# A change to a kernel

A Trainium2 kernel in raw Bass. Each change is traced through the code before it is run; then its result is given, and at the end why.

## The inputs

The reference program's inputs, by name, type and shape:

~~~text
L0_attn_a_x: float32 [4, 512, 128]
L0_attn_a_in_proj_w: float32 [256, 128]
L0_attn_a_conv_w: float32 [128, 8]
L0_attn_a_conv_b: float32 [128]
L0_attn_a_x_proj_w: float32 [40, 128]
L0_attn_a_dt_proj_w: float32 [128, 8]
L0_attn_a_dt_proj_b: float32 [128]
L0_attn_a_A_log: float32 [128, 16]
L0_attn_a_D_param: float32 [128]
L0_attn_a_out_proj_w: float32 [128, 128]
L0_attn_a_ln1_g: float32 [128]
L0_attn_a_ln1_b: float32 [128]
L0_attn_a_ln2_g: float32 [128]
L0_attn_a_ln2_b: float32 [128]
L0_attn_a_w1: float32 [512, 128]
L0_attn_a_b1: float32 [512]
L0_attn_a_w2: float32 [128, 512]
L0_attn_a_b2: float32 [128]
L0_attn_b_ln1_g: float32 [128]
L0_attn_b_ln1_b: float32 [128]
L0_attn_b_Wqkv: float32 [128, 384]
L0_attn_b_bqkv: float32 [384]
L0_attn_b_Wo: float32 [128, 128]
L0_attn_b_bo: float32 [128]
L0_attn_b_ln2_g: float32 [128]
L0_attn_b_ln2_b: float32 [128]
L0_attn_b_W1: float32 [128, 512]
L0_attn_b_b1: float32 [512]
L0_attn_b_W2: float32 [512, 128]
L0_attn_b_b2: float32 [128]
L0_ffn_gate_w: float32 [128, 24]
L0_ffn_gate_b: float32 [24]
L0_ffn_w1: float32 [24, 128, 512]
L0_ffn_b1: float32 [24, 512]
L0_ffn_w2: float32 [24, 512, 128]
L0_ffn_b2: float32 [24, 128]
~~~

## The kernel

This version passes the check below. Parts that the changes do not touch are left out, as marked.

~~~python
from contextlib import ExitStack
import numpy as np
import concourse.bass as bass
from concourse import mybir
P = 128
D = 128
NB = 4
T = 512
TT = T // P
NT = NB * TT
NS = 16
NCONV = 8
RANK = 8
FF = 512
FB = FF // P
NE = 24
# ... lines 17 to 19 left out
NH = 16
HD = 8
# ... lines 22 to 32 left out
LEAD = 4
# ... lines 34 to 40 left out
AX_X = mybir.AxisListType.X
class Core:
    def __init__(self, nc, ctx, io, out):
        self.nc, self.ctx, self.io, self.out = nc, ctx, io, out
        self.bank = ctx.enter_context(nc.psum_tensor("bank", [P, 8, T], F32))
# ... lines 46 to 49 left out
        self.ident = self.sb("ident", [P, P])
        self.identb = self.sb("identb", [P, P], BF16)
# ... lines 52 to 66 left out
        self.apart = self.sem("apart")
        self.identb_set = self.sem("identb_set")
    def sb(self, name, shape, dt=F32, ctx=None):
        return (ctx or self.ctx).enter_context(self.nc.sbuf_tensor(name, shape, dt))
    def sem(self, name, ctx=None):
        return (ctx or self.ctx).enter_context(self.nc.semaphore(name))
    def tiles(self, k):
        return self.bank[:, k, :].rearrange("p (t n) -> p t n", n=P)
class Stage:
    def __init__(self, core, tag):
        self.core, self.tag, self.ctx = core, tag, ExitStack()
        self.leading, self.sems = [], []
    def sb(self, name, shape, dt=F32):
        return self.core.sb(f"{self.tag}_{name}", shape, dt, self.ctx)
    def sem(self, name):
        s = self.core.sem(f"{self.tag}_{name}", self.ctx)
        self.sems.append(s)
        return s
# ... lines 85 to 106 left out
        self.st, self.tag = st, tag
    def sb(self, name, shape, dt=F32):
        return self.st.sb(f"{self.tag}_{name}", shape, dt)
    def sem(self, name):
        return self.st.sem(f"{self.tag}_{name}")
# ... lines 112 to 114 left out
    def __init__(self, st, name, of=None):
# ... lines 116 to 121 left out
        self.shift = st.sb(name + "_shift", [P, NT])
# ... lines 123 to 126 left out
        self.shift_ready = st.sem(name + "_shift_ready")
# ... lines 128 to 130 left out
def norm_stats(v, ln, src, b):
    tiles = range(b * TT, b * TT + TT)
# ... lines 133 to 162 left out
def keep_busy(pe, core, f, n, ident=None):
# ... lines 164 to 166 left out
def combine(v, core, added, b, layer):
    tiles = range(b * TT, b * TT + TT)
# ... lines 169 to 175 left out
class Experts:
    def __init__(self, core, st, layer, ln_in, room, banks=(2, 3)):
        self.core, self.layer, self.ln_in = core, layer, ln_in
        self.T_BANK, self.R_BANK = banks
        st = self.st = st.part(f"e{layer}")
        sb, sem, lead = st.sb, st.sem, st.lead
# ... lines 182 to 187 left out
        self.partition = sb("partition", [P, 1])
        self.offset = sb("offset", [SLOT_TILES, 3])
        self.spare = sb("spare", [P, SLOT_TILES])
        self.ones = sb("ones", [SLOT_TILES, P])
# ... lines 192 to 226 left out
        self.turned, self.xT_ready, self.score_ready, self.score_biased = \
# ... lines 228 to 252 left out
    def load_tables(self, sp):
        e, io = self, self.core.io
        sp.dma_start(e.gate_w[:], io["gate_w"]).then_inc(e.gate_in, 16)
        sp.dma_start(e.gate_b[:], io["gate_b"].partition_broadcast(P)).then_inc(e.gate_in, 16)
        for dst, name in ((e.iota_e, "iota_e"), (e.base_e, "base_e")):
            sp.dma_start(dst[:], io[name].partition_broadcast(P)).then_inc(e.tables_in, 16)
        for dst, name in ((e.below, "below"), (e.onesb, "onesb"), (e.spare, "spare"), (e.partition, "partition"),
                          (e.offset, "offset"), (e.ones, "ones")):
# ... lines 261 to 266 left out
        e, core = self, self.core
        sp.wait_ge(core.sent, 16 * TOPK * NT * e.layer)
        sp.wait_ge(e.first_row_ready, 1)
        def step(j, q, loop=False):
# ... lines 271 to 290 left out
    def send(self, g, b, k, tiles=range(TT)):
# ... lines 292 to 304 left out
        e, core = self, self.core
# ... lines 306 to 318 left out
        e, core = self, self.core
# ... lines 320 to 324 left out
        def step(j, q, loop=False):
# ... lines 326 to 382 left out
        e, core, X, XF = self, self.core, self.core.X, self.core.XN
        bank, layer = core.bank, e.layer
        v.wait_ge(e.counted_up, 1)
        number = e.partition[0:SLOT_TILES, :]
        count = bank[0:SLOT_TILES, 6, 0:NE]
# ... lines 388 to 455 left out
        e, core = self, self.core
# ... lines 457 to 464 left out
    def grade(self, pe, b):
        e, core = self, self.core
        pe.wait_ge(e.xT_ready, LEAD + b + 1)
        pe.wait_ge(e.place_ready, LEAD + b)
        for t in range(TT):
            mm = pe.matmul(core.bank[:, e.R_BANK, t * NE:t * NE + NE], e.xT[:, b % 2, t * P:t * P + P], e.gate_w[:],
                           start=True, stop=True)
        mm.then_inc(e.score_ready, 1)
    def rank(self, pe, b):
# ... lines 474 to 478 left out
        for t in range(1, TT):
            pe.matmul(out[:, t * NE:], e.onesb[:], flat(e.memberb[:, p, 0:TT - t, :]), start=False, stop=False,
                      skip_group_check=True)
# ... lines 482 to 487 left out
    def tensor(self, pe):
        e, core = self, self.core
        bank = core.bank
# ... lines 491 to 502 left out
        def step(j, q):
            if e.has(j, 0, False):
                pe.wait_ge(core.slot_in[q], e.gathered + (j // AHEAD) * 16 + 16)
                pe.wait_ge(e.xsT_ready, LEAD + j - 1)
                pe.transpose(core.tiles(q % 2)[:, 0, :], e.xs[:, q, 0:D], core.ident[:]).then_inc(e.slot_turned, 1)
            if e.has(j, 1, False):
# ... lines 509 to 512 left out
                for f in range(FB):
                    mm = pe.matmul(core.tiles(2 + mp)[:, f, :], e.w1b[:, (q + 3) % 4, f * P:f * P + P],
                                   e.xsT[:, mp, :], start=True, stop=True)
                mm.then_inc(e.mm1_done, 1)
            if e.has(j, 2, False):
# ... lines 518 to 521 left out
                for f in range(FB):
                    mm = pe.matmul(core.tiles(4 + mp)[:, 0, :], e.hid[:, mp, f * P:f * P + P],
                                   core.w2all[:, bass.ds(x, 1), f, :].rearrange("p a n -> p (a n)"), start=(f == 0), stop=(f == FB - 1))
                mm.then_inc(e.mm2_done, 1)
        for j in range(SLOT_TILES + 2):
            step(j, j % AHEAD)
def mamba(core, st):
    nc, io, bank, X = core.nc, core.io, core.bank, core.X
# ... lines 530 to 537 left out
    w1 = st.sb("w1", [P, FF])
    b1 = st.sb("b1", [P, FB])
# ... lines 540 to 569 left out
    YZ = DX
# ... lines 571 to 578 left out
    a_exp, a_ready = st.sem("a_exp"), st.sem("a_ready")
# ... lines 580 to 599 left out
    with nc.Block() as block:
        W_LOADS = 11
        @block.sync
        def _(sp):
            def load_x(b):
                sp.dma_start(X[:, b * TT:b * TT + TT, :], io["x"][b].rearrange("(t p) d -> p t d", p=P)).then_inc(x_in[b], 16)
            load_x(0)
            sp.dma_start(core.ident[:], io["ident"]).then_inc(core.consts_in, 16)
            load_x(1)
            sp.dma_start(vec[:], io["vec_a"]).then_inc(vec_in, 16)
            sp.dma_start(convw[:], io["conv_w"]).then_inc(vec_in, 16)
            sp.dma_start(win[:], io["in_proj_t"]).then_inc(win_in, 16)
            load_x(2)
            load_x(3)
            sp.dma_start(pick_s[:], io["pick"]).then_inc(pick_in, 16)
            sp.dma_start(a_neg[:], io["a_log"]).then_inc(alog_in, 16)
            sp.dma_start(wx[:, 0:RANK], io["x_proj_t"][:, 0:RANK]).then_inc(w_in, 16)
            for r in range(3):
                sp.dma_start(wx[:, RANK + 32 * r:RANK + 32 * r + 32],
                             io["x_proj_t"][:, RANK:RANK + 32]).then_inc(w_in, 16)
            sp.dma_start(wdt[:], io["dt_proj_t"]).then_inc(w_in, 16)
            sp.dma_start(wout[:], io["out_proj_t"]).then_inc(w_in, 16)
            sp.dma_start(w1[:], io["a_w1_t"]).then_inc(w_in, 16)
            sp.dma_start(b1[:], io["a_b1_t"]).then_inc(w_in, 16)
            sp.dma_start(w2[:], io["a_w2_t"].rearrange("(f p) n -> p f n", p=P)).then_inc(w_in, 16)
            sp.dma_start(b2[:], io["a_b2"].partition_broadcast(P)).then_inc(w_in, 16)
            sp.dma_start(core.identb[:], io["identb"]).then_inc(w_in, 16)
            for x in range(0, NE, LOAD_EXPERTS):
                sp.dma_start(core.w1all[:, x:x + LOAD_EXPERTS, :],
                             io["e_w1"][x:x + LOAD_EXPERTS].rearrange("e d f -> d e f")).then_inc(core.experts_in, 16)
# ... lines 630 to 634 left out
            for x in range(ZERO_LOADS):
                rows = core.xrows[x * REGION:min(x * REGION + REGION, XROWS), :]
                n = rows.shape[0] // P // ZERO_ROWS
                sp.dma_start(rows.rearrange("(p a r) d -> p a (r d)", p=P, r=ZERO_ROWS),
                             nothing[:].unsqueeze(1).to_broadcast([P, n, ZERO_ROWS * ROW])).then_inc(core.zeroed, 16)
# ... lines 640 to 643 left out
        def _(g):
# ... lines 645 to 653 left out
            for k in range(NB * NS):
                if on_pool(k + 2):
                    g.wait_ge(b_copied, pool_drives(k + 3))
                    g.tensor_tensor(dbx[3], dbx[3], DX[:, (k + 2) // NS, :],
                                    ALU.mult).then_inc(pool_dbx_ready, 1)
# ... lines 659 to 661 left out
                g.tensor_tensor(hc[:, k % 4, :], h[:, k % 2, :], c_sb[:, k % 2, :], ALU.mult).then_inc(hc_ready, 1)
# ... lines 663 to 665 left out
            g.wait_ge(w_in, 16 * W_LOADS)
# ... lines 667 to 699 left out
        def _(act):
# ... lines 701 to 703 left out
            def turned(b):
# ... lines 705 to 736 left out
            act.wait_ge(w_in, 16 * W_LOADS)
# ... lines 738 to 747 left out
            act.wait_ge(a_ready, 1)
# ... lines 749 to 764 left out
            def bend(b):
                act.wait_ge(ffn_ready, LEAD + b - 1)
                for f in range(FB):
                    act.wait_ge(h1_ready, LEAD + FB * b + f + 1)
                    act.activation(hT[b % 2][:, f, :], bank[:, 4 + f, :], ACT.Relu,
                                   bias=b1[:, f:f + 1]).then_inc(h1_relu, 1)
# ... lines 771 to 784 left out
        def _(v):
# ... lines 786 to 793 left out
            for j in range(PE_TAPS):
                v.tensor_scalar(taps[:, j, :], core.ident[:], convw[:, j:j + 1], None, ALU.mult).then_inc(taps_ready, 1)
            v.tensor_scalar(dskip[:], core.ident[:], vec[:, DSKIP:DSKIP + 1], None, ALU.mult).then_inc(taps_ready, 1)
# ... lines 797 to 811 left out
            def split(b):
# ... lines 813 to 817 left out
                v.tensor_tensor(rest[:], bank[0:96, 3, :], BC[:, b, :], ALU.subtract).then_inc(split_step, 1)
# ... lines 819 to 822 left out
                v.tensor_tensor(BC[64:96, b, :], rest[64:96, :], mid[64:96, :], ALU.subtract).then_inc(bc_split, 1)
# ... lines 824 to 828 left out
            v.tensor_copy(pick[:], pick_s[:].unsqueeze(2).to_broadcast([96, 32, P])).then_inc(pick_ready, 1)
# ... lines 830 to 837 left out
            v.tensor_scalar(a_neg[:], a_neg[:], -1.0, None, ALU.mult).then_inc(a_ready, 1)
# ... lines 839 to 842 left out
            v.scalar_tensor_tensor(out=EXPV, in0=DX[:], scalar=1.0, in1=EXPV,
                                   op0=ALU.subtract, op1=ALU.subtract).then_inc(delta_step, 1)
            v.wait_ge(delta_step, 1)
            v.wait_ge(relu_ready, LEAD + NB)
            v.tensor_tensor(RELU, RELU, EXPV, ALU.subtract).then_inc(delta_step, 1)
# ... lines 848 to 852 left out
            v.tensor_tensor(DX[:], DELTA[:], XC[:], ALU.mult).then_inc(dx_ready, 1)
            v.wait_ge(dx_ready, 1)
            def drive(k):
                v.wait_ge(b_ready, LEAD + k + 1)
                v.wait_ge(h_ready, LEAD + k - 3)
                v.tensor_tensor(dbx[k % 4], bank[:, 4 + k % 2, :], DX[:, k // NS, :], ALU.mult).then_inc(dbx_ready, 1)
            def scan(k):
# ... lines 860 to 865 left out
                v.tensor_tensor_scan(h[:, k % 2, :], decay[:, k % 2, :], dbx[k % 4],
                                     0.0, ALU.mult, ALU.add).then_inc(h_ready, 1)
            def gate(b):
                v.wait_ge(hc_summed, LEAD + NS * b + NS)
                v.tensor_tensor(YZ[:, b, :], bank[:, b % 2, :], SZ[:, b, :], ALU.mult).then_inc(yz_ready, 1)
# ... lines 871 to 920 left out
        def _(pe):
# ... lines 922 to 933 left out
            def convolve(b):
                pe.wait_ge(xpad_ready, LEAD + b + 1)
                pe.wait_ge(late_done, LEAD + b - 1)
                for j in range(PE_TAPS):
                    mm = pe.matmul(bank[:, b % 2, :], taps[:, j, :], xpad[b % 2][:, j:j + T],
                                   start=(j == 0), stop=(j == PE_TAPS - 1))
                mm.then_inc(conv_ready, 1)
# ... lines 941 to 961 left out
            pe.wait_ge(w_in, 16 * W_LOADS)
# ... lines 963 to 1005 left out
            for b in range(NB):
                pe.wait_ge(yz_ready, b + 1)
                for t in range(TT):
                    mm = pe.matmul(core.tiles(4 + b)[:, t, :], YZ[:, b, t * P:t * P + P], wout[:], start=True, stop=True)
                mm.then_inc(proj_ready, 1)
# ... lines 1011 to 1024 left out
            def feed_forward(b, tiles=range(TT)):
# ... lines 1026 to 1028 left out
                for t in tiles:
                    for f in range(FB):
                        mm = pe.matmul(core.tiles(p)[:, t, :], hT[p][:, f, t * P:t * P + P], w2[:, f, :],
                                       start=(f == 0), stop=(f == FB - 1))
                if TT - 1 in tiles:
                    mm.then_inc(ffn_ready, 1)
# ... lines 1035 to 1062 left out
def attention(core, st):
    nc, io, bank, X = core.nc, core.io, core.bank, core.X
    UNITS = NB * NH // 4
    ROWS = 6 * HD
# ... lines 1067 to 1079 left out
    wo = st.sb("wo", [P, D])
    bo, b2 = st.sb("bo", [P, D]), st.sb("b2", [P, D])
    w1, b1 = st.sb("w1", [P, FF]), st.sb("b1", [P, FB])
    w2 = st.sb("w2", [P, FB, D])
    hide = st.sb("hide", [P, 2, 2, P], BF16)
# ... lines 1085 to 1088 left out
    turned = st.sb("turned", [P, 2, T])
    uT = [turned[:, p, :] for p in range(2)]
    front = st.sb("front", [P, 5 * T])
    qk = front[:, 3 * T:].rearrange("p (x n) -> p x n", n=T)
    tabs = st.sb("tabs", [P, NE * D])
    hT = [core.work[:, NB * p:NB * p + NB, :] for p in range(2)]
# ... lines 1095 to 1105 stand in the diff
    token_major = lambda x: x.rearrange("p b (t d) -> p (b t) d", d=D)
    oT = turned[:, 0, :]
    rsum = st.sb("rsum", [P, TT, 4])
    XA = V
    spaces = [tabs[:, 0:4 * T].bitcast(BF16).rearrange("p (s n) -> p s n", n=T), hT[0][:].rearrange("p f n -> p (f n)").bitcast(BF16)
              .rearrange("p (s n) -> p s n", n=T)]
    QS, KS = ([spaces[q // 2][:, 4 * (q % 2) + 2 * x:4 * (q % 2) + 2 * x + 2, :] for q in range(4)] for x in range(2))
    parts = [front[:, 0:3 * T].bitcast(BF16).rearrange("p (i n) -> p i n", n=T), hT[0][:].rearrange("p f n -> p (f n)").bitcast(BF16)
# ... lines 1114 to 1120 stand in the diff
    un_turned, uT_ready, q_ready, k_ready = map(st.lead, ("un_turned", "uT_ready", "q_ready", "k_ready"))
    qk_ready, rot_ready, v_ready, v_kept = map(st.lead, ("qk_ready", "rot_ready", "v_ready", "v_kept"))
# ... lines 1123 to 1129 stand in the diff
    shift_hi, shift_ready = st.lead("shift_hi"), st.lead("shift_ready")
    shift_turned, low_ready = st.lead("shift_turned"), st.lead("low_ready")
    av_done = [st.lead(f"av_done{n}") for n in range(3)]
    oT_ready, oT_turned, rsum_ready, a_ready = map(st.lead, ("oT_ready", "oT_turned", "rsum_ready", "a_ready"))
    at_turned, aT_ready, proj_ready, xa_ready, xa_added = map(st.sem, ("at_turned", "aT_ready", "proj_ready", "xa_ready", "xa_added"))
    xa_turned, xaT_ready, h1_ready, h1_gelu = map(st.lead, ("xa_turned", "xaT_ready", "h1_ready", "h1_gelu"))
    ffn_ready, x_done, bias_added = st.lead("ffn_ready"), st.lead("x_done"), st.sem("bias_added")
    part_copied, rest_ready = [st.sem(f"part_copied{n}") for n in range(2)], st.sem("rest_ready")
# ... lines 1138 to 1144 stand in the diff
    pair_of = lambda u, n: (ROUNDS[len(PEAKS) * u + n], ROUNDS[len(PEAKS) * u + n] + 1)
    group = lambda a, n=ROWS: slice(64 * a, 64 * a + n)
    scores_of = lambda q, k: FIRST + 2 * ((q + k) % 2)
    def sweep(eng, prepare, step):
        prepare()
        for q in range(4):
            step(q, 0, q, 2, first=(q == 0))
        with eng.Fori(1, UNITS // 4 - 1) as i:
            for q in range(4):
                step(i * 4 + q, i, q, 2)
        for q in range(4):
# ... lines 1156 to 1162 stand in the diff
    room = dict(scratch=spare, w1b=spare, rows1=front[:, 0:NT * ROW], xT=turn_odd[:].rearrange("p a n -> p (a n)"), b2all=tabs[:],
                xs=v_tiles[:, 0:AHEAD * ROW], hid=v_tiles[:, AHEAD * ROW:], ysb=plain[:, 0:4 * D], xsT=plain[:, 4 * D:6 * D])
# ... lines 1165 to 1169 left out
    A_BANK, P_BANK, X_BANK = (0, 0, 0, 1), (1, 1, 1, 1), (0, 1, 0, 1)
    with nc.Block() as block:
        @block.sync
        def _(sp):
            for dst, name in ((vec, "vec_b"), (wqkv, "wqkv")):
                sp.dma_start(dst[:], io[name]).then_inc(qkv_in, 16)
# ... lines 1176 to 1183 stand in the diff
            sp.dma_start(w2[:], io["b_w2"].rearrange("(f p) n -> p f n", p=P)).then_inc(w_in, 16)
            e.load_tables(sp)
            placed = stacks.rearrange("x b h (d r) n -> x (b h d) r n", d=HD)
            def keep(b, p):
                for x, runs in ((0, Q_PARTS), (1, K_PARTS)):
                    sp.wait_ge(part_ready[x], b + 1)
                    r = 0
                    for run in runs:
                        n, i = len(run), 3 * x + run[0]
                        src = parts[p][:, i:i + n, :] if run[0] < run[-1] else parts[p][:, i, :].unsqueeze(1).to_broadcast([P, n, T])
# ... lines 1194 to 1196 left out
            def load(u, q):
                for x, S in ((0, QS), (1, KS)):
                    src = flat[x, bass.ds(u * 4, 4)].rearrange("(a s) r n -> a r s n", a=2)
                    for a in range(2):
                        sp.dma_start(S[q][64 * a:64 * a + ROWS, :, :], src[a]).then_inc(unit_in[q], 16)
# ... lines 1202 to 1209 stand in the diff
            for x in range(2):
                for p in range(2):
# ... lines 1212 to 1222 stand in the diff
        @block.gpsimd
        def _(g):
            def times_cos(b):
# ... lines 1226 to 1228 left out
                for x in range(2):
                    g.wait_ge(rope_ready, LEAD + 2 * b + x - 3)
                    g.tensor_tensor(side[b % 2][:, x, :], qk[:, x, :], cos[:], ALU.mult).then_inc(cos_ready, 1)
# ... lines 1232 to 1240 left out
            norm_pool(g, core, ln_0, 1)
            times_cos(3)
# ... lines 1243 to 1249 stand in the diff
                g.memset(va[p][:, :, :, HD:HD + 1], 1.0).then_inc(va_set, 1)
            g.wait_ge(va_set, 4)
            g.wait_ge(v_kept, LEAD + NB)
            def values(u, p):
                tile0, col0 = u // 4 * TT, u % 4 * 32
                apart(g, core)
                bias = bv[:, bass.ds(col0, 32)].rearrange("p (h d) -> p h d", d=HD).unsqueeze(1).to_broadcast([P, TT, 4, HD])
# ... lines 1257 to 1259 left out
            def add_bias(b):
                for B, bias in ((XB, bo), (X, b2)):
                    t = slice(b * TT, b * TT + TT)
                    g.tensor_tensor(B[:, t, :], B[:, t, :], bias[:].unsqueeze(1).to_broadcast([P, TT, D]), ALU.add)\
# ... lines 1264 to 1266 left out
            g.wait_ge(w_in, 16 * W_LOADS)
# ... lines 1268 to 1297 left out
            g.wait_ge(av_done[2], LEAD + UNITS - 2)
# ... lines 1299 to 1332 left out
        def _(act):
# ... lines 1334 to 1356 left out
            def keep_v(b):
                act.wait_ge(v_ready, LEAD + b + 1)
                act.activation(V[:, b * TT:b * TT + TT, :], core.tiles(6), ACT.Identity).then_inc(v_kept, 1)
# ... lines 1360 to 1387 left out
            def keep_shift(u, p):
                act.wait_ge(shift_turned, LEAD + u + 1)
                act.activation(low[p][:], low_turned, ACT.Identity).then_inc(low_ready, 1)
            def keep_output(u):
                act.wait_ge(av_done[2], LEAD + u + 1)
                act.wait_ge(oT_turned, LEAD + u)
                act.activation(oT[:], bank[:, 7, :], ACT.Identity).then_inc(oT_ready, 1)
# ... lines 1395 to 1401 left out
            def prepare():
                keep_shift(0, 0)
            def step(u, i, q, more, first=False):
                for k in range(STEPS):
                    act.wait_ge(scored, LEAD + STEPS * u + k + 1)
# ... lines 1407 to 1420 stand in the diff
            act.wait_ge(w_in, 16 * W_LOADS)
            def bend(b):
                act.wait_ge(ffn_ready, LEAD + b - 1)
                for f in range(FB):
                    act.wait_ge(h1_ready, LEAD + FB * b + f + 1)
                    act.activation(hT[b % 2][:, f, :], bank[:, H_BANK[f], :], ACT.Gelu,
                                   bias=b1[:, f:f + 1]).then_inc(h1_gelu, 1)
# ... lines 1428 to 1439 left out
        def _(v):
# ... lines 1441 to 1444 left out
            def times_sin(b):
                for x in range(2):
# ... lines 1447 to 1449 left out
                    v.tensor_tensor(turnedqk[b % 2][:, x, :], core.bank[:, ROT[x], :], sin[:], ALU.mult).then_inc(sin_ready, 1)
# ... lines 1451 to 1456 left out
            def take_first(b):
                for x in range(2):
                    t = turnedqk[b % 2][:, x, :]
                    v.wait_ge(part_copied[0], 2 * b + x + 1)
                    v.tensor_tensor(t, t, part[b % 2][x][0], ALU.subtract).then_inc(rest_ready, 1)
            def take_second(b):
                for x in range(2):
# ... lines 1464 to 1477 stand in the diff
            v.wait_ge(rope_in, 16 * 3)
            times_sin(0)
# ... lines 1480 to 1483 left out
                rotate(b)
                take_second(b - 1)
# ... lines 1486 to 1516 stand in the diff
                                .rearrange("p t (h d) -> p t h d", d=HD), o[:, :, :, 0:HD],
                                rsum[:].unsqueeze(3).to_broadcast([P, TT, 4, HD]), ALU.mult).then_inc(a_ready, 1)
            def add_skip(b):
# ... lines 1520 to 1523 left out
                v.tensor_tensor(XA[:, t, :], core.tiles(P_BANK[b]), XB[:, t, :], ALU.add).then_inc(xa_ready, 1)
# ... lines 1525 to 1527 left out
            def scale_xa(b):
                v.wait_ge(ln_2.mean_var_ready, b * TT + TT)
                v.wait_ge(ln_2.rstd_ready, b + 1)
                for t in range(TT):
                    i = b * TT + t
                    v.tensor_scalar(UN2[b][:, t, :], XA[:, i, :], ln_2.mv[:, i, 0:1], ln_2.rs[:, i:i + 1],
# ... lines 1534 to 1546 stand in the diff
                if more == 0:
# ... lines 1548 to 1555 stand in the diff
                    scale_xa(0)
# ... lines 1557 to 1564 stand in the diff
            def finish(b):
                v.wait_ge(xa_added, b + 1)
                v.wait_ge(ffn_ready, LEAD + b + 1)
                v.tensor_tensor(X[:, b * TT:b * TT + TT, :], X[:, b * TT:b * TT + TT, :], core.tiles(b % 2),
# ... lines 1569 to 1589 left out
        def _(pe):
# ... lines 1591 to 1598 left out
            for b in range(NB):
# ... lines 1600 to 1606 left out
                for t in range(TT):
                    mm = pe.matmul(core.tiles(6)[:, t, :], uT[b % 2][:, t * P:t * P + P], wqkv[:, 2 * D:],
                                   start=True, stop=True)
                mm.then_inc(v_ready, 1)
# ... lines 1611 to 1614 left out
                for x in range(2):
                    pe.wait_ge(sin_ready, LEAD + 2 * b + x - 1)
                    pe.wait_ge(qk_ready, LEAD + 2 * b + x + 1)
# ... lines 1618 to 1627 stand in the diff
                    for h in range(2):
# ... lines 1629 to 1652 stand in the diff
                first_peaks(0, 0)
                pe.wait_ge(qk_ready, LEAD + 2 * NB)
                pe.wait_ge(sin_ready, LEAD + 2 * NB)
                pe.wait_ge(v_kept, LEAD + NB)
                for n in range(1, len(PEAKS)):
                    first_peaks(0, n)
                    keep_busy(pe, core, 7, 1, core.identb)
                pe.wait_ge(unit_in[1], 64)
                first_peaks(1, 0)
                turn_shift(0, 0)
                for n in range(1, len(PEAKS)):
                    first_peaks(1, n)
                    if n < 3:
                        keep_busy(pe, core, 7, 1, core.identb)
# ... lines 1667 to 1677 stand in the diff
                pe.wait_ge(exp_ready, LEAD + STEPS * u + k - 1)
                if k < 2:
                    mm = score(q, f, k, 0, 0)
                elif k < 4:
                    score(q, f, k - 2, 3, 0)
                    mm = score(q, f, k - 2, 1, P)
                else:
                    score(q, f, 0, 2, 0)
                    mm = score(q, f, 1, 2, 2 * P)
                mm.then_inc(scored, 1)
            def outputs(p, kt):
                w = T - kt * P
                for j in range(4):
                    a, s = j // 2, j % 2
                    k, col = ((s, 0), (2 + s, P), (4, 2 * P * s), (2 + s, 0))[kt]
                    mm = pe.matmul(bank[32 * j:32 * j + 32, 7, kt * P:], va[p][:, kt, j, :], prob[k][:, a, col:col + w],
                                   start=(kt == 0), stop=(kt == 2), skip_group_check=True)
                return mm
            def last_outputs(u, p):
                pe.wait_ge(cleared, LEAD + STEPS * u + 5)
                outputs(p, 2).then_inc(av_done[2], 1)
# ... lines 1699 to 1705 stand in the diff
                    pe.wait_ge(peak_read, LEAD + NP * UNITS)
                pe.wait_ge(a_ready, LEAD + 4 * b + 4)
                pe.wait_ge(aT_ready, b)
                for t in range(TT):
                    tr = pe.transpose(core.tiles(A_BANK[b])[:, t, :], A[:, b * TT + t, :], core.ident[:])
                tr.then_inc(at_turned, 1)
            def project_a(b):
                pe.wait_ge(aT_ready, b + 1)
                pe.wait_ge(xa_ready, b)
                for t in range(TT):
                    mm = pe.matmul(core.tiles(P_BANK[b])[:, t, :], aT[b][:, t * P:t * P + P], wo[:], start=True, stop=True)
                mm.then_inc(proj_ready, 1)
            def turn_xa(b):
# ... lines 1719 to 1722 left out
                for t in range(TT):
                    tr = pe.transpose(core.tiles(X_BANK[b])[:, t, :], UN2[b][:, t, :], core.ident[:])
# ... lines 1725 to 1771 stand in the diff
                for f in range(FB):
                    pe.wait_ge(h1_gelu, LEAD + FB * b + f - FB + 1)
                    pe.matmul(bank[:, H_BANK[f], :], w1[:, f * P:f * P + P], row(UT, b),
                              start=True, stop=True).then_inc(h1_ready, 1)
            def feed_forward(b, tiles=range(TT)):
# ... lines 1777 to 1779 left out
                for t in tiles:
                    for f in range(FB):
                        mm = pe.matmul(core.tiles(p)[:, t, :], hT[p][:, f, t * P:t * P + P], w2[:, f, :],
                                       start=(f == 0), stop=(f == FB - 1))
                if TT - 1 in tiles:
                    mm.then_inc(ffn_ready, 1)
            early, late = range(TT // 2), range(TT // 2, TT)
            last_outputs(UNITS - 1, 1)
            hidden(0)
            pe.wait_ge(a_ready, LEAD + UNITS - 1)
# ... lines 1790 to 1818 left out
def build(nc, io, out):
    with ExitStack() as ctx:
        core = Core(nc, ctx, io, out)
        st = Stage(core, "m")
# ... lines 1823 to 1825 left out
        st = Stage(core, "t")
        with st.ctx:
            attention(core, st)
def constants():
    bf16 = mybir.dt.np(BF16)
    line = lambda x: np.ascontiguousarray(x, dtype=np.float32).reshape(-1)
    tile = np.arange(SLOT_TILES)
    inverse = (np.float32(1.0) / np.float32(10000.0) ** (np.arange(0, HD, 2, dtype=np.float32) / np.float32(HD))).astype(np.float32)
    angle = np.tile(np.arange(T, dtype=np.float32)[None, :] * np.tile(inverse, 2)[:, None], (NH, 1))
    swap = np.zeros((HD, HD), np.float32)
    for d in range(HD // 2):
        swap[d + HD // 2, d] = -1.0
# ... lines 1838 to 1851 stand in the diff
                numbers=(P * np.arange(TOPK * NT)[None, :] + np.arange(P)[:, None]).astype(np.float32),
                partition=np.arange(P, dtype=np.float32)[:, None],
                spare=(P * (TOPK * NT + np.arange(SLOT_TILES))[None, :] + np.arange(P)[:, None]).astype(np.float32),
                below=np.triu(np.ones((P, P)), 1).astype(bf16),
                onesb=np.ones((P, P), bf16))
def layout(i):
    a = {k: np.asarray(v) for k, v in i.items()}
    A, B, E = "L0_attn_a_", "L0_attn_b_", "L0_ffn_"
    col = lambda x: x.reshape(-1, P).T
    return dict(
        x=a[A + "x"], in_proj_t=a[A + "in_proj_w"].T, conv_w=a[A + "conv_w"],
        vec_a=np.stack([a[A + n] for n in ("ln1_g", "ln1_b", "conv_b", "dt_proj_b", "D_param", "ln2_g", "ln2_b")], 1),
        x_proj_t=a[A + "x_proj_w"].T, dt_proj_t=a[A + "dt_proj_w"].T, a_log=a[A + "A_log"],
        out_proj_t=a[A + "out_proj_w"].T, a_w1_t=a[A + "w1"].T, a_b1_t=col(a[A + "b1"]),
        a_w2_t=a[A + "w2"].T, a_b2=a[A + "b2"],
        vec_b=np.stack([a[B + n] for n in ("ln1_g", "ln1_b", "ln2_g", "ln2_b")] +
                       [a[B + "bqkv"][0:D], a[B + "bqkv"][D:2 * D]], 1),
        wqkv=a[B + "Wqkv"], bv=a[B + "bqkv"][2 * D:], wo=a[B + "Wo"], bo=a[B + "bo"],
        b_w1=a[B + "W1"], b_b1_t=col(a[B + "b1"]), b_w2=a[B + "W2"], b_b2=a[B + "b2"],
# ... lines 1871 to 1873 left out
def kernel(**inputs):
# ... lines 1875 to 1878 left out
    io = {k: nc.dram_tensor(f"in_{k}", v.shape, mybir.dt.from_np(v.dtype), kind="ExternalInput").ap()
# ... lines 1880 to 1884 left out
~~~

## The check

Each version is built for the chip and then run in the instruction-level simulator with its race detector on. The run must end, and the outputs must be finite and agree with the reference within bounds. A version can fail by a data race, a semaphore race, a deadlock, NaN or inf, wrong values, a read of memory that it has not written, or a refusal by the build. The simulator fills memory that was never written with NaN and refuses most reads of bytes that still belong to an earlier tile. The race detector takes semaphore waits and drains, with what follows from them, as order. Queue order serves between TensorE's matmuls and transposes, except in the row-tile case below; on another engine it does not order a compute instruction's write after an earlier compute instruction's read, whatever the distance. It also counts as data races, when nothing orders them, two engines on one PSUM bank and 32-partition quadrant, reads included; two matmuls from different row tiles of one tiling mode into one bank and quadrant; and two Pool instructions in which different Q7 cores both read or both write the same 16 partitions, the cores being counted from each operand's start partition. A wait on an engine's compute instruction covers its earlier compute instructions. Most reads of SBUF or PSUM bytes last written under another tensor's name are refused, padding included.

## Change 1, to the kernel above

~~~diff
--- before.py
+++ after.py
@@ -1095,11 +1095,11 @@
     ropes = A[:].rearrange("p (b t) d -> p b (t d)", t=TT)
     side, turnedqk = ([x[:, 2 * i:2 * i + 2, :] for x in (ropes, hT[1])] for i in range(2))
     va = [tabs[:, (4 + p) * T:(5 + p) * T].rearrange("p (t h c) -> p t h c", h=4, c=32) for p in range(2)]
-    peak = [st.sb(f"peak{p}", [P, TT, 2, 2]) for p in range(2)]
-    shift = [st.sb(f"shift{p}", [P, TT, 2, 64], BF16) for p in range(2)]
-    low = [turned[:, 1, p * T // 2:(p + 1) * T // 2].bitcast(BF16) for p in range(2)]
-    low_turned = bank[:, 6, 0:T // 2].bitcast(BF16)
-    spread = st.sb("spread", [P, 4, P], BF16)
+    peak = [st.sb(f"peak{p}", [P, 2, 2, TT]) for p in range(2)]
+    shift = [st.sb(f"shift{p}", [P, 2, 2, 2, TT], BF16) for p in range(2)]
+    SHIFTS = 8 * TT
+    low = [st.sb(f"low{p}", [SHIFTS, P], BF16) for p in range(2)]
+    low_turned = bank[0:SHIFTS, 6, T - P // 2:].bitcast(BF16)
     UN = core.UN
     un_halves = UN[:].rearrange("p t d -> p (t d)").rearrange("p (k a n) -> p k a n", k=2, a=2)
     prob = [un_halves[:, 0], un_halves[:, 1], hT[1][:, 0:2, :], hT[1][:, 2:4, :], turn_odd[:]]
@@ -1114,7 +1114,7 @@
              .rearrange("p (i n) -> p i n", n=T)]
     part = [[[parts[p][:, 3 * x + i, :] for i in range(3)] for x in range(2)] for p in range(2)]
     qkv_in, rope_in, w_in = st.sem("qkv_in"), st.sem("rope_in"), st.sem("w_in")
-    low_set, va_set = st.sem("low_set"), st.sem("va_set")
+    va_set = st.sem("va_set")
     ln_0, ln_2, ln_next = (Norm(st, n) for n in ("ln_0", "ln_2", "ln_next"))
     ln_1 = Norm(st, "ln_1", of=ln_0)
     added = [st.sem("first_added"), st.sem("second_added")]
@@ -1123,7 +1123,8 @@
     cos_ready, sin_ready, rope_ready = map(st.lead, ("cos_ready", "sin_ready", "rope_ready"))
     part_ready = [st.sem(f"part_ready{x}") for x in range(2)]
     part_out = [[st.sem(f"part_out{x}_{p}") for p in range(2)] for x in range(2)]
-    unit_in = [st.sem(f"unit_in{q}") for q in range(4)]
+    unit_in, shift_in = ([st.sem(f"{n}{q}") for q in range(4)] for n in ("unit_in", "shift_in"))
+    ends_in = st.sem("ends_in")
     va_ready = st.lead("va_ready")
     peak_scored, peak_read = st.lead("peak_scored"), st.lead("peak_read")
     scored, exp_ready, cleared = map(st.lead, ("scored", "exp_ready", "cleared"))
@@ -1138,7 +1139,11 @@
     PEAKS = [(3, (0,)), (3, (1,)), (2, (0,)), (2, (1,)), (1, (0, 1)), (0, (0, 1))]
     NP = 2 * len(PEAKS)
     STEPS = 5
-    ACROSS, FIRST, LAST = (0, 1), 2, 4
+    FIRST, LAST = 2, 4
+    HALVES = ((0, 1), (0, 0), (2, 0), (1, 1), (1, 0), (2, 1), (4, 0), (4, 1), (3, 0), (5, 1), (5, 0), (3, 1))
+    home = lambda n, a: 6 if n in (2, 3) else a
+    homes = [home(*x) for x in HALVES]
+    freed_by = lambda i: max(j for j in range(i - NP, i) if homes[j] == homes[i])
     ROUNDS = (0, 2, 4, 0, 2, 4, 0, 2, 4, 2, 4, 0)
     read_before = lambda r: max([i + 1 for i in range(r) if ROUNDS[i] == ROUNDS[r]], default=0)
     read_of = lambda f: max(i + 1 for i in range(len(ROUNDS)) if ROUNDS[i] == f)
@@ -1156,7 +1161,7 @@
             step(UNITS - 4 + q, UNITS // 4 - 1, q, min(2, 3 - q))
     def after(i, q, n):
         return i + (q + n) // 4, (q + n) % 4
-    W_LOADS = 8
+    W_LOADS = 7
     UT = A[:].rearrange("p (b t) d -> p b (t d)", t=TT)
     plain = A[:].rearrange("p t d -> p (t d)")
     spare = UN[:].rearrange("p t d -> p (t d)")
@@ -1176,8 +1181,7 @@
             sp.dma_start(bv[:], io["bv"].partition_broadcast(P)).then_inc(qkv_in, 16)
             for dst, name in ((rot, "rot"), (cos, "cos"), (sin, "sin")):
                 sp.dma_start(dst[:], io[name]).then_inc(rope_in, 16)
-            for dst, name in ((hide, "hide"), (spread, "spread"),
-                              (wo, "wo"), (w1, "b_w1"), (b1, "b_b1_t")):
+            for dst, name in ((hide, "hide"), (wo, "wo"), (w1, "b_w1"), (b1, "b_b1_t")):
                 sp.dma_start(dst[:], io[name]).then_inc(w_in, 16)
             for dst, name in ((bo, "bo"), (b2, "b_b2")):
                 sp.dma_start(dst[:], io[name].partition_broadcast(P)).then_inc(w_in, 16)
@@ -1202,8 +1206,20 @@
             keep(0, 0)
             for x in range(2):
                 sp.wait_ge(part_out[x][0], 16 * PLACED)
+            def load_ends(q):
+                for a in range(2):
+                    sp.dma_start(KS[q][64 * a + ROWS:64 * a + ROWS + 2, :, :], io["ends"]).then_inc(ends_in, 16)
+            def load_shift(u, q):
+                sp.wait_ge(low_ready, LEAD + u + 1)
+                for a in range(2):
+                    for h in range(2):
+                        r = 64 * a + ROWS + h
+                        sp.dma_start(QS[q][r:r + 1, :, :].rearrange("r s (t n) -> r (s t) n", n=P),
+                                     low[q % 2][16 * a + 8 * h:16 * a + 8 * h + 8, :].unsqueeze(0)).then_inc(shift_in[q], 16)
             load(0, 0)
             load(1, 1)
+            load_ends(0)
+            load_ends(1)
             keep(1, 1)
             keep(2, 0)
             keep(3, 1)
@@ -1212,11 +1228,17 @@
                     sp.wait_ge(part_out[x][p], 16 * PLACED * 2)
             load(2, 2)
             load(3, 3)
+            load_ends(2)
+            load_ends(3)
+            load_shift(0, 0)
             with sp.Fori(0, UNITS // 4 - 1) as i:
                 for q in range(4):
                     u = i * 4 + q
+                    load_shift(u + 1, (q + 1) % 4)
                     sp.wait_ge(scored, LEAD + STEPS * u + STEPS)
                     load(u + 4, q)
+            for q in range(1, 4):
+                load_shift(UNITS - 4 + q, q)
             sp.wait_ge(xa_turned, LEAD + NB)
             e.load_bias(sp)
             e.sync(sp)
@@ -1243,7 +1265,6 @@
             norm_pool(g, core, ln_0, 2)
             norm_pool(g, core, ln_0, 3)
             for p in range(2):
-                g.memset(shift[p][:], 0.0).then_inc(low_set, 1)
                 g.memset(va[p][:], 0.0).then_inc(va_set, 1)
             g.wait_ge(va_set, 2)
             for p in range(2):
@@ -1407,14 +1428,14 @@
                     act.wait_ge(av_done[k // 2], LEAD + u)
                     f = scores_of(q, k)
                     act.activation(prob[k], bank[:, f:f + 2, :], ACT.Exp, scale=SCALE).then_inc(exp_ready, 1)
-                    if k == 1 and not first:
+                    if k == 0 and not first:
                         keep_output(u - 1)
+                    if k == 1 and more:
+                        keep_shift(u + 1, 1 - q % 2)
                     if more == 1 and k % 2 == 0:
                         turned_a(k // 2)
                     if more == 0 and k in (1, 3, 4):
                         turned_xa((1, 3, 4).index(k))
-                if more:
-                    keep_shift(u + 1, 1 - q % 2)
             sweep(act, prepare, step)
             keep_output(UNITS - 1)
             act.preload_act_table(ACT.Gelu)
@@ -1464,14 +1485,20 @@
                     v.wait_ge(part_copied[1], 2 * b + x + 1)
                     v.tensor_tensor(part[b % 2][x][2], turnedqk[b % 2][:, x, :], part[b % 2][x][1],
                                     ALU.subtract).then_inc(part_ready[x], 1)
-            def read_peaks(u, p, n, across=ACROSS):
+            def read_half(p, n, a, f):
                 qt, ss = PEAKS[n]
                 w = (qt + 1) * P
+                v.tensor_reduce(peak[p][:, a, ss[0]:ss[-1] + 1, qt],
+                                bank[:, f, 0:len(ss) * w].rearrange("p (j n) -> p j n", n=w),
+                                AX_X, ALU.max).then_inc(peak_read, 1)
+            def read_first(u, n):
                 for a in range(2):
                     v.wait_ge(peak_scored, LEAD + NP * u + 2 * n + a + 1)
-                    v.tensor_reduce(peak[p][:, qt, a, ss[0]:ss[-1] + 1],
-                                    bank[:, across[a], 0:len(ss) * w].rearrange("p (j n) -> p j n", n=w),
-                                    AX_X, ALU.max).then_inc(peak_read, 1)
+                    read_half(u, n, a, pair_of(u, n)[a])
+            def read_peaks(u, p, halves):
+                for i in halves:
+                    v.wait_ge(peak_scored, LEAD + NP * u + i + 1)
+                    read_half(p, *HALVES[i], homes[i])
             for b in range(NB):
                 join(b)
             v.wait_ge(qkv_in, 16 * 3)
@@ -1486,31 +1513,32 @@
             times_sin(NB - 1)
             take_first(NB - 2)
             rotate(NB - 1)
-            read_peaks(0, 0, 0, pair_of(0, 0))
+            read_first(0, 0)
             take_second(NB - 2)
-            read_peaks(0, 0, 1, pair_of(0, 1))
+            read_first(0, 1)
             take_first(NB - 1)
-            read_peaks(0, 0, 2, pair_of(0, 2))
+            read_first(0, 2)
             take_second(NB - 1)
-            v.wait_ge(low_set, 2)
             def split_peaks(u, p):
                 v.wait_ge(peak_read, LEAD + NP * u + NP)
                 apart(v, core)
-                v.tensor_scalar(shift[p][:, :, :, 0:2], peak[p][:], -1.0, None, ALU.mult).then_inc(shift_hi, 1)
+                v.tensor_scalar(shift[p][:, :, 0, :, :], peak[p][:], -1.0, None, ALU.mult).then_inc(shift_hi, 1)
                 v.wait_ge(shift_hi, LEAD + u + 1)
                 apart(v, core)
-                v.scalar_tensor_tensor(out=shift[p][:, :, :, 32:34], in0=peak[p][:], scalar=-1.0,
-                                       in1=shift[p][:, :, :, 0:2], op0=ALU.mult, op1=ALU.subtract).then_inc(shift_ready, 1)
+                v.scalar_tensor_tensor(out=shift[p][:, :, 1, :, :], in0=peak[p][:], scalar=-1.0,
+                                       in1=shift[p][:, :, 0, :, :], op0=ALU.mult, op1=ALU.subtract).then_inc(shift_ready, 1)
             def prepare():
                 for n in range(3, len(PEAKS)):
-                    read_peaks(0, 0, n, pair_of(0, n))
+                    read_first(0, n)
                 split_peaks(0, 0)
                 for n in range(len(PEAKS)):
-                    read_peaks(1, 1, n, pair_of(1, n))
-            def normalise(u):
+                    read_first(1, n)
+            def normalise(u, coming=None):
                 v.wait_ge(oT_turned, LEAD + u + 1)
-                o = core.tiles(6).rearrange("p t (h c) -> p t h c", c=32)
+                o = core.tiles(7).rearrange("p t (h c) -> p t h c", c=32)
                 v.reciprocal(rsum[:], o[:, :, :, HD]).then_inc(rsum_ready, 1)
+                if coming:
+                    read_peaks(*coming)
                 v.wait_ge(rsum_ready, LEAD + u + 1)
                 apart(v, core)
                 v.tensor_tensor(A[:, bass.ds(u // 4 * TT, TT), bass.ds(u % 4 * 32, 32)]
@@ -1534,13 +1562,10 @@
                                     ALU.subtract, ALU.mult).then_inc(ln_2.normed, 1)
             def step(u, i, q, more, first=False):
                 p = q % 2
-                if more > 1:
-                    read_peaks(u + 2, p, 0)
                 if more:
                     split_peaks(u + 1, 1 - p)
                 if more > 1:
-                    for n in range(1, 4):
-                        read_peaks(u + 2, p, n)
+                    read_peaks(u + 2, p, range(5))
                 if more == 1:
                     add_skip(0)
                     measure_xa(0)
@@ -1548,8 +1573,11 @@
                     add_skip(2)
                     measure_xa(2)
                     scale_xa(1)
-                if not first:
-                    normalise(u - 1)
+                between = (u + 2, p, range(5, 6)) if more > 1 else None
+                if first:
+                    read_peaks(*between)
+                else:
+                    normalise(u - 1, between)
                 if more == 1:
                     add_skip(1)
                     measure_xa(1)
@@ -1557,8 +1585,7 @@
                 if more == 0:
                     scale_xa(2)
                 if more > 1:
-                    for n in range(4, len(PEAKS)):
-                        read_peaks(u + 2, p, n)
+                    read_peaks(u + 2, p, range(6, NP))
             sweep(v, prepare, step)
             normalise(UNITS - 1)
             e.number_rows(v)
@@ -1618,10 +1645,10 @@
                     pe.matmul(bank[:, ROT[x], :], rot[:], qk[:, x, :], start=True, stop=True).then_inc(rot_ready, 1)
             pe.wait_ge(w_in, 16 * W_LOADS)
             pe.wait_ge(uT_ready, LEAD + NB)
-            def cross(u, q, n, a, across):
+            def cross(q, n, a, f):
                 qt, ss = PEAKS[n]
                 w = (qt + 1) * P
-                out = [bank[:, across[a], i * w:i * w + w] for i in range(len(ss))]
+                out = [bank[:, f, i * w:i * w + w] for i in range(len(ss))]
                 for i, s in enumerate(ss):
                     pe.matmul(out[i], QS[q][group(a), s, qt * P:qt * P + P], KS[q][group(a), s, 0:w],
                               start=True, stop=False, skip_group_check=True)
@@ -1629,24 +1656,19 @@
                         mm = pe.matmul(out[i][:, qt * P:], hide[group(a, 64), 0, h, :], hide[group(a, 64), 1, h, :],
                                        start=False, stop=(h == 1), skip_group_check=True)
                 mm.then_inc(peak_scored, 1)
-            def peaks(u, q, n):
-                for a in range(2):
-                    pe.wait_ge(peak_read, LEAD + NP * u + 2 * n - 1 + a)
-                    cross(u, q, n, a, ACROSS)
+            def peaks(u, q, i):
+                pe.wait_ge(peak_read, LEAD + NP * u + freed_by(i) + 1)
+                cross(q, *HALVES[i], homes[i])
             def first_peaks(u, n):
                 seen = read_before(len(PEAKS) * u + n)
                 for a in range(2):
                     if seen:
                         pe.wait_ge(peak_read, LEAD + 2 * seen - 1 + a)
-                    cross(u, u, n, a, pair_of(u, n))
+                    cross(u, n, a, pair_of(u, n)[a])
             def turn_shift(u, p):
                 pe.wait_ge(shift_ready, LEAD + u + 1)
-                pe.wait_ge(a_ready, LEAD + u - 1)
                 apart(pe, core)
-                for t in range(TT):
-                    mm = pe.transpose(low_turned[:, t * P:t * P + P], shift[p][:, t, :, :].rearrange("p a n -> p (a n)"),
-                                      core.identb[:])
-                mm.then_inc(shift_turned, 1)
+                pe.transpose(low_turned, shift[p][:].rearrange("p a h s t -> p (a h s t)"), core.identb[:]).then_inc(shift_turned, 1)
             def prepare():
                 keep_busy(pe, core, 2, 4)
                 pe.wait_ge(unit_in[0], 64)
@@ -1667,11 +1689,8 @@
             def score(q, f, s, kt, col):
                 w = T - kt * P
                 for a in range(2):
-                    pe.matmul(bank[:, f + a, col:col + w], KS[q][group(a), s, kt * P:kt * P + P],
-                              QS[q][group(a), s, kt * P:], start=True, stop=False, skip_group_check=True)
-                for a in range(2):
-                    mm = pe.matmul(bank[:, f + a, col:col + w], spread[group(a, 34), 2 * a + s, :],
-                                   low[q % 2][group(a, 34), kt * P:], start=False, stop=True, skip_group_check=True)
+                    mm = pe.matmul(bank[:, f + a, col:col + w], KS[q][group(a, ROWS + 2), s, kt * P:kt * P + P],
+                                   QS[q][group(a, ROWS + 2), s, kt * P:], start=True, stop=True, skip_group_check=True)
                 return mm
             def scores(u, q, k):
                 f = scores_of(q, k)
@@ -1699,7 +1718,7 @@
             def turn_output(u):
                 pe.wait_ge(oT_ready, LEAD + u + 1)
                 for t in range(TT):
-                    mm = pe.transpose(core.tiles(6)[:, t, :], oT[:, t * P:t * P + P], core.ident[:])
+                    mm = pe.transpose(core.tiles(7)[:, t, :], oT[:, t * P:t * P + P], core.ident[:])
                 mm.then_inc(oT_turned, 1)
             def turn_a(b):
                 if b == 0:
@@ -1725,47 +1744,57 @@
                 tr.then_inc(xa_turned, 1)
             def step(u, i, q, more, first=False):
                 p, (i2, q2) = q % 2, after(i, q, 2)
-                def coming_peaks(n):
+                def coming_peaks(*halves):
                     if more > 1:
-                        peaks(u + 2, q2, n)
-                    elif more == 1 and n < 5:
+                        for i in halves:
+                            peaks(u + 2, q2, i)
+                def tail(n):
+                    if more == 1 and n < 5:
                         (turn_a, project_a)[n % 2](n // 2)
                     elif more == 0 and n == 0:
                         project_a(2)
                     elif more == 0 and n in (1, 2, 5):
                         turn_xa((1, 2, 5).index(n))
-                pe.wait_ge(low_ready, LEAD + u + 1)
-                if first:
-                    pe.wait_ge(peak_read, LEAD + 2 * read_of(FIRST))
-                scores(u, q, 0)
                 if more > 1:
                     pe.wait_ge(unit_in[q2], 64 * (i2 + 1))
+                if first:
+                    pe.wait_ge(ends_in, 16 * 8)
+                    pe.wait_ge(peak_read, LEAD + 2 * NP)
                 coming_peaks(0)
-                if first:
-                    pe.wait_ge(peak_read, LEAD + 2 * read_of(LAST))
-                scores(u, q, 1)
+                pe.wait_ge(shift_in[q], 64 * (i + 1))
+                scores(u, q, 0)
+                tail(0)
+                coming_peaks(1)
                 if not first:
                     last_outputs(u - 1, 1 - p)
-                coming_peaks(1)
+                tail(1)
+                coming_peaks(2, 3)
+                scores(u, q, 1)
+                coming_peaks(4)
+                if more:
+                    turn_shift(u + 1, 1 - p)
+                if not first:
+                    turn_output(u - 1)
+                coming_peaks(5)
                 scores(u, q, 2)
+                tail(2)
+                coming_peaks(6, 7)
                 scores(u, q, 3)
-                coming_peaks(2)
+                coming_peaks(8)
                 pe.wait_ge(va_ready, LEAD + u + 1)
                 pe.wait_ge(cleared, LEAD + STEPS * u + 2)
                 if not first:
-                    pe.wait_ge(oT_ready, LEAD + u)
+                    pe.wait_ge(a_ready, LEAD + u)
                 outputs(p, 0).then_inc(av_done[0], 1)
-                coming_peaks(3)
-                if not first:
-                    turn_output(u - 1)
+                tail(3)
+                coming_peaks(9)
                 scores(u, q, 4)
-                coming_peaks(4)
+                tail(4)
+                coming_peaks(10, 11)
                 pe.wait_ge(cleared, LEAD + STEPS * u + 4)
                 outputs(p, 1)
-                if more:
-                    turn_shift(u + 1, 1 - p)
                 outputs(p, 3).then_inc(av_done[1], 1)
-                coming_peaks(5)
+                tail(5)
             sweep(pe, prepare, step)
             def hidden(b):
                 pe.wait_ge(xaT_ready, LEAD + b + 1)
@@ -1838,14 +1867,11 @@
         swap[d, d + HD // 2] = 1.0
     later = np.triu(np.full((P, P), FAR, np.float32), 1)
     eye = np.eye(P, dtype=np.float32)
-    spread = np.zeros((P, 4, P), np.float32)
-    for j in range(4):
-        spread[[64 * (j // 2) + j % 2, 64 * (j // 2) + 32 + j % 2], j, :] = 1.0
     split = lambda x: np.tile(x.reshape(2, 64, P).transpose(1, 0, 2), (2, 1, 1))
     hide = np.stack([split(eye), split(later)], 1)
     return dict(cos=np.cos(angle), sin=np.sin(angle), rot=np.kron(np.eye(NH, dtype=np.float32), swap),
                 hide=hide.astype(bf16),
-                spread=spread.astype(bf16), ident=eye, identb=eye.astype(bf16),
+                ends=np.ones((2, 2, T), bf16), ident=eye, identb=eye.astype(bf16),
                 pick=np.tile(np.eye(32, dtype=np.float32), (3, 1)),
                 iota_e=line(np.arange(NE)), base_e=line(REGION * np.arange(NE)), ones=np.ones((SLOT_TILES, P), np.float32),
                 offset=np.stack([0 * tile, P * tile, -P * tile], 1).astype(np.float32),
~~~

### Trace

1. The diff in order.
- Buffers: `peak` becomes [P,2,2,TT], `shift` [P,2,2,2,TT] bf16 and `low` two [32,P] bf16 tiles. `low_turned` is `bank[0:32, 6, 448:512]` read as bf16. `spread` and `low_set` go.
- Semaphores `shift_in` (4) and `ends_in` are new.
- `ACROSS` gives way to `HALVES`, `homes` and `freed_by`, with peaks in banks 0, 1 and 6. `W_LOADS` is 7.
- SP gains `load_ends` and `load_shift`. Pool loses the memset of `shift`.
- ACT moves `keep_output` to k=0 and `keep_shift` to k=1.
- DVE reads half by half, one half inside `normalise`. The output tiles move from bank 6 to bank 7.
- PE: `cross`, `peaks`, `turn_shift`, `score` (50 rows) and `step` are reordered.
- Constants: `ends` replaces `spread`.

2. Shapes. `SHIFTS` = 32, and `shift[p]` flattens to 2·2·2·4 = 32 columns. The transpose of [128,32] gives [32,128] bf16, and 64 fp32 columns hold 128 bf16. `split_peaks` writes `shift[p][:, :, 0, :, :]`, [P,2,2,4], the shape of `peak[p]`; h=1 takes the low part. Both halves are fully written, so the lost memset leaves no unwritten byte.

3. Load counts. The `w_in` list has hide, wo, w1, b1 (4), bo and b2 (2) and w2 (1), which makes 7 and equals `W_LOADS`.

4. Does the shift reach the right rows? The column index of `shift` is 16a+8h+4s+t. `load_shift` reads `low[q%2][16a+8h : +8]`, (s t) by n, into QS row 64a+48+h viewed as (s t) n. It matches. KS rows 48 and 49 take `ends`, [2,2,512] of ones, so the product adds hi+lo. `group(a, 50)` starts at partition 0 or 64. The scores are sound.

5. New semaphore totals. `load_shift` issues 4 DMAs, 64 per unit, and PE waits `64 * (i + 1)`. `load_ends` is called 4 times with 2 DMAs each, 128, and the wait is `16 * 8`. Both are full sums.

6. Can SP, PE, ACT and DVE block each other? In trip u=0, SP needs `low_ready` LEAD+2 from `keep_shift(1)`. That needs `turn_shift(1)`, which PE issues before `scores(0, 0, 2)`, needing units 1 and 2 loaded; load(2,2) stands before the loop. In a middle trip, PE needs `unit_in` of u+2, which SP loads after `scored` of u-2. DVE in `normalise(u-1)` waits for half 5, which PE issues straight after `turn_output(u-1)`. No cycle appears. In the last steps the remaining `load_shift` calls are for q=1..3, and they match `keep_shift` while `more` is nonzero.

7. `low` reuse: `keep_shift(u+1)` rewrites `low[1-p]`, last read by the DMAs for u-1. PE waited on their `shift_in` before `scores(u-1, ., 0)`, and ACT is behind `scored` of u. That is ordered. A `load_shift` for u+1 writes a QS slot last used by u-3, and SP has passed `scored` of u-1.

8. `freed_by`. `homes` = [1,0,6,1,0,6,0,1,6,1,0,6]. The results for i=0..11 are -3,-2,-1,0,1,2,4,3,5,7,6,8. With +1, half 0 waits for 12u-2, half 2 for 12u, half 4 for 12u+2, half 5 for 12u+3. Each covers the last DVE read of the same bank by a peak. In the first step PE also waits for `LEAD + 2 * NP`, so the first units' banks are free. The peaks among themselves are ordered.

9. Bank 6 has another tenant, `low_turned` in quadrant 0. Columns 0..383 serve the peaks and 448..511 the transpose, so bytes are disjoint. But the Trainium skill's PSUM page states that two engines collide on bank and quadrant whatever the columns. What orders PE's transpose against DVE's read of half 2? In step u=0, PE issues half 2 of unit 2 into bank 6, then half 3, `scores(.,1)`, half 4 (waits reads 0 and 1), then `turn_shift(1, 1)`. That waits only for `shift_ready` LEAD+2, which DVE signals in `split_peaks(1)`, before `read_peaks(2, p, range(5))`. Read 2 needs `peak_read` 12·2+3, and PE first waits for this at half 5, after the transpose. `scores(.,1)` waits on `exp_ready` in its printed line, an ACT event. The transpose and read 2 of bank 6, quadrant 0, have no order.

10. The other side: `keep_shift(u+1)` on ACT reads `low_turned` after `shift_turned`. PE then runs `turn_output(u-1)`, waiting for `oT_ready` LEAD+u. That comes from `keep_output(u-1)`, now issued at k=0, before the k=1 exp and before `keep_shift`. Next, `coming_peaks(5)` waits only for `peak_read` and its matmuls write all 128 partitions of bank 6. In the first step even `turn_output` is absent. PE next gets an ACT event later than `keep_shift` from `scores(.,4)`, where `exp_ready` counts k=2. So the matmul of half 5 and ACT's read of bank 6 are unordered, and DVE's read of half 5 against ACT's read likewise.

11. Could `apart(pe, core)` close this? Its body is left out. It takes only the engine and core, with no unit count, and stands before the transpose, so it cannot order the later half 5 against `keep_shift`.

12. Does bank 7 hold? `outputs(p, 0)` waits for `a_ready` LEAD+u, the end of `normalise(u-1)`; `turn_output` follows `oT_ready`, ACT's read of bank 7. It is ordered.

13. Weighing. The values look right, and no hang or illegal shape was found. The unordered pairs in bank 6 arise in the first step and recur in each step with coming peaks. The forecast is a data race in the form of a PSUM bank conflict between `turn_shift`/`keep_shift` and halves 2 and 5.

Verdict before the run: it fails with a data race (chance of passing: 8 in 100).

### Result

The version was refused by the build.

~~~text
ValueError: I-9180: neuron-cc cannot compile the DMA traced at kernel.py:1217. Its source access pattern on t_low0 is [[1, 1], [64, 16], [1, 64]] ([step, count] in elements, after Bass reshaped it to match the other side), starting at element 0. Dim 0 has a step of 1, but dim 0 on SB visits partitions, which are 128 elements apart in this tensor. To stay inside one partition, make that partition dim 0 with a count of 1 and put the steps in later dims, for example tile[p : p + 1, :].rearrange("o (a b) -> o a b", b=...). To visit several partitions, step a multiple of 128 elements, or issue one DMA for each step of dim 0.
  line 1909, in kernel: r = _run(nc, [{f"in_{k}": v for k, v in arrays.items()}], core_ids=[0])
~~~

## Trying a fix

The message refuses the source of `load_shift`'s DMA. `low[...][16 * a + 8 * h:..., :].unsqueeze(0)` puts a one-element dim before eight partition rows of 128 elements, so dim 0 is [1, 1] and 1024 elements follow, printed as [64, 16], [1, 64]. Only dim 0 may visit partitions. The destination is one partition of QS, whose eight 128-element pieces are free-dim steps, so one side spans partitions where the other must not. The repair takes one DMA for each row 16a+8h+4s+t: 32 per unit, hence a wait for 512 instead of 64. Steps 9 and 10 also hold: bank 6 needs read 2 before `turn_shift`, and `low_ready` before half 5. Both waits belong on PE, which issues the transpose and the half.

~~~diff
--- before.py
+++ after.py
@@ -1215,6 +1215,9 @@
                     for h in range(2):
                         r = 64 * a + ROWS + h
-                        sp.dma_start(QS[q][r:r + 1, :, :].rearrange("r s (t n) -> r (s t) n", n=P),
-                                     low[q % 2][16 * a + 8 * h:16 * a + 8 * h + 8, :].unsqueeze(0)).then_inc(shift_in[q], 16)
+                        for s in range(2):
+                            for t in range(TT):
+                                c = 16 * a + 8 * h + TT * s + t
+                                sp.dma_start(QS[q][r:r + 1, s, t * P:t * P + P],
+                                             low[q % 2][c:c + 1, :]).then_inc(shift_in[q], 16)
             load(0, 0)
             load(1, 1)
@@ -1762,5 +1765,5 @@
                     pe.wait_ge(peak_read, LEAD + 2 * NP)
                 coming_peaks(0)
-                pe.wait_ge(shift_in[q], 64 * (i + 1))
+                pe.wait_ge(shift_in[q], 16 * SHIFTS * (i + 1))
                 scores(u, q, 0)
                 tail(0)
@@ -1772,8 +1775,12 @@
                 scores(u, q, 1)
                 coming_peaks(4)
+                if more > 1:
+                    pe.wait_ge(peak_read, LEAD + NP * (u + 2) + 3)
                 if more:
                     turn_shift(u + 1, 1 - p)
                 if not first:
                     turn_output(u - 1)
+                if more > 1:
+                    pe.wait_ge(low_ready, LEAD + u + 2)
                 coming_peaks(5)
                 scores(u, q, 2)
~~~

Both sides of each DMA now name one partition and 128 adjacent elements, and 32 increments of 16 equal the new wait. DVE reads half 2 without needing the transpose, and `keep_shift` needs only `scores` 1 and the transpose, so neither new wait should close a cycle. The risks are a further bank or buffer race that the refusal hid, something in left-out lines, and a build limit met by 32 small DMAs per unit. Chance of passing: 62 in 100.

The patched version passed the check.

The run confirms the patch as a whole in the simulator; the patched version was not run on a chip. One row per DMA cures the refused pattern, at 32 DMAs per unit instead of 4. The two PE waits cover the pairs of steps 9 and 10, and give up overlap in bank 6: the transpose with DVE's read of half 2, and half 5 with `keep_shift`. No run tested those waits alone, so their need is argued from the printed lines.

## Why change 1 failed

The Trainium skill's DMA page gives the deciding rule: an SBUF-side pattern takes its partitions from dim 0 only. Before the change `low` stayed on its own partitions as a matmul operand, so no DMA regrouped it.

For bank 6 the PSUM page's rule decides: two engines on one bank and quadrant need an order whatever the columns. Before the change the peaks of the steps used banks 0 and 1 through `ACROSS`, so none shared a bank with `low_turned`.

On a chip. The build refuses this version, so no program exists and nothing reaches a chip.

The trace in hindsight. Step 4 went wrong. It matched "16a+8h+4s+t" on both sides and closed with "It matches", so it treated the SBUF source as flat memory. It never asked which dimension carried the partitions, although `.unsqueeze(0)` visibly moves them off dim 0. Step 13's "no hang or illegal shape was found" repeats the omission. The printed line and the DMA page's rule about a non-leading dimension that steps partitions showed the fault before the run, though not the refusal: the page says that such a pattern builds and runs but mis-addresses.

The bank 6 race of steps 9 and 10 was never reported by a run, since the build stopped first; the printed waits still support it. The patched version does not have it: PE waits for `peak_read` at `LEAD + NP * (u + 2) + 3` before `turn_shift`, and for `low_ready` at `LEAD + u + 2` before `coming_peaks(5)`. Even had the race been certain, a refusal by the build comes ahead of it.

To carry over. When a change adds a DMA that regroups the partitions of an SBUF tensor, write out both access patterns and check that on each SBUF side dim 0 alone carries the partitions. An `unsqueeze(0)` on a multi-partition slice breaks this even when the element order matches; one DMA for each source row allows the regrouping, with the wait's count raised to the new number of DMAs.
